# A change to a kernel

A Trainium2 kernel in raw Bass. Each change is traced through the code before it is run; then its result is given, and at the end why.

## The inputs

From the reference program:

~~~python
kernel_name = 'mk_xattn_ffn_d1_seqx_r8_71bc03'
~~~

The reference program's inputs, by name, type and shape:

~~~text
x: float32 [16, 128, 128]
ctx_1024: float32 [16, 128, 128]
L0_xattn_Wq: float32 [8, 64]
L0_xattn_bq: float32 [64]
L0_xattn_Wk: float32 [8, 64]
L0_xattn_bk: float32 [64]
L0_xattn_Wv: float32 [8, 64]
L0_xattn_bv: float32 [64]
L0_xattn_Wo: float32 [1024, 128]
L0_xattn_bo: float32 [128]
L0_ffn_router_w: float32 [128, 8]
L0_ffn_wv: float32 [8, 128, 512]
L0_ffn_sv: float32 [8, 1, 512]
L0_ffn_w: float32 [8, 128, 512]
L0_ffn_s: float32 [8, 1, 512]
L0_ffn_w1: float32 [8, 512, 128]
L0_ffn_s1: float32 [8, 1, 128]
~~~

## The kernel

This version passes the check below. Parts that the changes do not touch are left out, as marked.

~~~python
from contextlib import ExitStack
import concourse.bass as bass
from concourse import mybir
ALU = mybir.AluOpType
ACT = mybir.ActivationFunctionType
AX_X = mybir.AxisListType.X
F32 = mybir.dt.float32
I32 = mybir.dt.int32
U32 = mybir.dt.uint32
P = 128
NT = 16
G = 4
NG = NT // G
H = 16
HD = 8
DK = 64
E = 8
F = 512
FC = F // P
TOP = 2
ROWW = P + 2
TOKENS = NT * P
REGION = TOKENS + P
TILES = (TOP * TOKENS + E * (P - 1)) // P
SPARE = TOP * G
assert SPARE >= TILES - TOP * TOKENS // P
EARLY_G = NG // 2
EARLY = -(-(TOP * TOKENS * EARLY_G // NG - E * (P - 1)) // P)
LEFT = TILES - EARLY
assert REGION % P == 0
ROWS = E * REGION + SPARE * P
NOWHERE = 1 << 20
XB = 12
EPS = 1e-5
SCALE = DK ** -0.5
def xattn_moe_kernel(nc, x, ctx, Wq, bq, Wk, bk, Wv, bv, Wo, bo, router_w, wv, sv, w, s, w1, s1, out):
    stack = ExitStack()
    with stack:
        def sb(name, shape, dt=F32):
            return stack.enter_context(nc.sbuf_tensor(name, shape, dt))
        def sem(name):
            return stack.enter_context(nc.semaphore(name))
        bank = [stack.enter_context(nc.psum_tensor(f"bank{i}", [P, 512], F32)) for i in range(8)]
        halves = {"at": 256}
        def in_bank7(*shape):
            many = 1
            for n in shape:
                many *= n
            at = slice(halves["at"], halves["at"] + many)
            halves["at"] += many
            assert halves["at"] <= 512
            if len(shape) == 1:
                return bank[7][:, at]
            return bank[7][:, at].rearrange("p (a b) -> p a b", a=shape[0])
        expert_col, best = in_bank7(G, E), in_bank7(G)
        r_sum, r_inv, place = in_bank7(G), in_bank7(G), in_bank7(TOP, G)
        routed = nc.dram_tensor("routed", [ROWS, ROWW], F32, kind="Internal").ap()
        expert_out = nc.dram_tensor("expert_out", [TOP * TOKENS, P], F32, kind="Internal").ap()
        ident = sb("ident", [P, P])
        ones = sb("ones", [P, P])
        before = sb("before", [P, P])
# ... lines 62 to 83 left out
        out_biasT = sb("out_biasT", [P, HD])
        q_proj = sb("q_proj", [P, HD + 1, H])
        wq_sum = sb("wq_sum", [DK, 1])
        o_proj = sb("o_proj", [P, P])
        router = sb("router", [P, E])
        x_sb = sb("x_sb", [P, NT, P])
        ctx_sb = sb("ctx_sb", [P, NT, P])
        ctx_ig = sb("ctx_ig", [P, NT, HD, H])
        stats = sb("stats", [P, NT, 6])
        mv = sb("mv", [P, NT, 2])
        rstd = sb("rstd", [P, NT])
        shift = sb("shift", [P, NT])
        vtmp = sb("vtmp", [P, NT])
        xn = sb("xn", [P, 2, P])
        xnT = sb("xnT", [P, G, P])
        qk = sb("qk", [P, 2, HD, H * H])
        neg_max = sb("neg_max", [P, 2, H])
        scoresT = sb("scoresT", [P, 2, P])
        shifted = sb("shifted", [P, 2, H, H])
        probs = sb("probs", [P, 2, H, H])
        rowsum = sb("rowsum", [P, 2, H])
        rowinv = sb("rowinv", [P, 2, H])
        pv = sb("pv", [P, 2, H, H, HD])
        zT = sb("zT", [P, 2, P])
        mv2 = sb("mv2", [P, NT, 2])
        vtmp2 = sb("vtmp2", [P, G])
        centre2 = sb("centre2", [P, G])
        root_p = sb("root_p", [P, G])
        sum2 = sb("sum2", [P, NT])
        squares = sb("squares", [P, 2, P])
        rstd2 = sb("rstd2", [P, G])
# ... lines 115 to 160 left out
        got = [pv[:, g // 2, (g % 2) * HD:(g % 2 + 1) * HD, :, :].rearrange("p g h i -> p (g h i)")
               for g in range(NG)]
        fin = qk[:, :, :, :].rearrange("p a (q i) s -> p (a q) (i s)", q=2)
        ld_small, ld_wo, ld_bo, ld_router, ld_sv = (sem(n) for n in (
            "ld_small", "ld_wo", "ld_bo", "ld_router", "ld_sv"))
        ld_x = [sem(f"ld_x{g}") for g in range(NG)]
        ld_ctx = [sem(f"ld_ctx{g}") for g in range(NG)]
        ld_wv, ld_wg, ld_gs, ld_w1, ld_s1 = (sem(n) for n in ("ld_wv", "ld_wg", "ld_gs", "ld_w1", "ld_s1"))
        pool_set = sem("pool_set")
        setup_pe, setup_dve, setup_step = sem("setup_pe"), sem("setup_dve"), sem("setup_step")
        ln1_mv, ln1_rstd, ln1_shift = sem("ln1_mv"), sem("ln1_rstd"), sem("ln1_shift")
        ln1_eps, ln1_centre = sem("ln1_eps"), sem("ln1_centre")
        ln1_stats = sem("ln1_stats")
        ctx_turned = sem("ctx_turned")
        xn_ready, xnT_psum, xnT_ready = sem("xn_ready"), sem("xnT_psum"), sem("xnT_ready")
        q_psum, qk_ready = sem("q_psum"), sem("qk_ready")
        sT_psum, sT_ready = sem("sT_psum"), sem("sT_ready")
        s_psum, max_ready, s_shifted = sem("s_psum"), sem("max_ready"), sem("s_shifted")
        p_ready, sum_ready, inv_ready, p_normed = (sem(n) for n in ("p_ready", "sum_ready", "inv_ready", "p_normed"))
        pv_pool, pv_dve = sem("pv_pool"), sem("pv_dve")
        zT_psum, zT_ready, o_psum, x2_ready = (sem(n) for n in ("zT_psum", "zT_ready", "o_psum", "x2_ready"))
        sv_ready, bias_psum = sem("sv_ready"), sem("bias_psum")
        w1_scaled = sem("w1_scaled")
        mean2_ready = sem("mean2_ready")
        mv2_ready, eps2_ready, rstd2_ready, centre2_ready, shift2_ready = (
            sem(n) for n in ("mv2_ready", "eps2_ready", "rstd2_ready", "centre2_ready", "shift2_ready"))
        xn2_ready, carry_ready, meta_ready = sem("xn2_ready"), sem("carry_ready"), sem("meta_ready")
        rows_ready, xn2T_psum, xn2T_ready, logits_psum = (
            sem(n) for n in ("rows_ready", "xn2T_psum", "xn2T_ready", "logits_psum"))
        logits_shifted, logits_exp, picked_ready, gates_ready, rank_psum, pos_ready = (
            sem(n) for n in ("logits_shifted", "logits_exp", "picked_ready", "gates_ready", "rank_psum", "pos_ready"))
        route_step = sem("route_step")
        scattered = [[sem(f"scattered{g}_{b}") for b in range(2)] for g in range(NG)]
        counts_psum, counts_read, table_step, early_ready, table_ready, spared = (
            sem(n) for n in ("counts_psum", "counts_read", "table_step", "early_ready", "table_ready", "spared"))
        ends_ready, pool_table, left_ready = sem("ends_ready"), sem("pool_table"), sem("left_ready")
        prefilled = [sem(f"prefilled{g}") for g in range(NG)]
        xs_loaded = [sem(f"xs_loaded{b}") for b in range(XB)]
        y_sent = [sem(f"y_sent{b}") for b in range(XB)]
        xsT_psum, xsT_ready, gate_psum, val_psum = (
            sem(n) for n in ("xsT_psum", "xsT_ready", "gate_psum", "val_psum"))
        g_tile_ready, v_tile_ready = sem("g_tile_ready"), sem("v_tile_ready")
        act_ready, hid_ready, y_psum, yo_ready = (sem(n) for n in ("act_ready", "hid_ready", "y_psum", "yo_ready"))
        CHUNKS = [(0, 4), (4, 4), (8, 4), (12, 3), (15, 1)]
        got_rows = [sem(f"got_rows{n}") for n in range(len(CHUNKS))]
        pair_sum, fin_ready, stored = sem("pair_sum"), sem("fin_ready"), sem("stored")
        POOL_SET, EPS_SET = 17, 8
        SHARES = {3: 4, 6: 8, 7: 6, 10: 8, 11: 6}
        assert sum(SHARES.values()) == E * FC
        AHEAD = 2
        POOL_KEYS = 11
        NORM, LOGITS, PLACES = 6, 7, 8
        EARLY_TABLE = EARLY_G * G + 3
        POOL_TILES = NT - 2
        def sends(n):
            return {9: 2, 10: 3, 11: 5, 12: G * TOP} if n < EARLY_G - 1 else {9: 2, 11: G * TOP}
        def tile_at(g, j, lag):
            t = g * G + (AHEAD + j - lag)
            if isinstance(t, int) and not 0 <= t < NT:
                return None
            return t, (AHEAD + j - lag) % 2
        def quarter_of(j, lag):
            return (AHEAD + j - lag) % G
        def q_bank(b):
            return bank[1 + 4 * b]
        def group_at(g, j, lag):
            if (AHEAD + j - lag) % G:
                return None
            n = g + (AHEAD + j - lag) // G
            return None if isinstance(n, int) and not 0 <= n < NG else (n,)
        def picked_at(n):
            return picked_of[n % 2][:, :, 1:].rearrange("p e t -> p t e")
        def carry_at(n):
            return picked_of[n % 2][:, :, 0]
        def set_of(n):
            return (0, 1, 0, 2)[n]
        def second_on(t):
            return not isinstance(t, int) or t >= 2
        def first_on(t):
            return not isinstance(t, int) or t >= 1
        STEADY = range(-G, NT - AHEAD)
        def got_of(t0, many):
            return got[t0 // G][:, t0 % G * TOP * P:(t0 % G + many) * TOP * P].rearrange("p (t n) -> p t n", t=many)
        def values(eng, t, b, g0, g1):
            many = g1 - g0
            keys = ctx_sb[:, t, :].rearrange("p (g i) -> p g i", g=H)
            return eng.tensor_tensor(pv[:, b, g0:g1, :, :],
                                     probs[:, b, :, g0:g1].rearrange("p h g -> p g h").unsqueeze(3).to_broadcast([P, many, H, HD]),
                                     keys[:, g0:g1, :].unsqueeze(2).to_broadcast([P, many, H, HD]), ALU.mult)
        def landed(eng, n):
            for half in scattered[n]:
                eng.wait_ge(half, 16 * G * TOP // 2)
        full = (TILES - 3) // XB
        assert TILES - 3 == full * XB
        def ffn_steps(eng, ffn, first):
            for k in range(first, XB):
                ffn(0, k)
            with eng.Fori(1, full) as i:
                for k in range(XB):
                    ffn(i, k)
            for k in range(2):
                ffn(full, k)
        def y_bank(t, c):
            return bank[5] if isinstance(t, int) and t == 1 else bank[5 + c % 2]
        def ffn_tile(i, k, ahead, stages):
            if ahead not in stages:
                return None
            c = 1 + k + ahead
            if isinstance(i, int) and not 0 <= i * XB + c < TILES:
                return None
            return i * XB + c, c, i
        def uses(i, c):
            return i + (c // XB + 1)
        def experts_of(eng, table, at, many):
            table(eng.tensor_tensor_scan(tile_end[:, :], ones[:, 0:E], n_tiles[:, :], 0.0, ALU.mult, ALU.add))
            table(eng.tensor_tensor(passed[:, 0:many, :], tile_no[:, 0:many, :],
                                    tile_end[:, :].unsqueeze(1).to_broadcast([P, many, E]), ALU.is_ge))
            table(eng.tensor_reduce(tile_e[:, at], passed[:, 0:many, :], AX_X, ALU.add))
            table(eng.tensor_scalar(w_off[:, at], tile_e[:, at], float(E - 1), float(F), ALU.min, ALU.mult))
            table(eng.tensor_scalar(s_off[:, at], tile_e[:, at], float(E - 1), float(P), ALU.min, ALU.mult))
        def jumps_of(eng, table, at, many):
            table(eng.tensor_tensor(jumps[:, 0:many, :], passed[:, 0:many, :],
                                    jump[:, :].unsqueeze(1).to_broadcast([P, many, E]), ALU.mult))
            table(eng.tensor_reduce(tile_row[:, at], jumps[:, 0:many, :], AX_X, ALU.add))
        twice = lambda w: w.unsqueeze(1).to_broadcast([w.shape[0], 2, DK])
        SMALL = ((q9[0:HD, :], Wq), (k9[0:HD, :], Wk), (q9[HD:HD + 1, :], bq.unsqueeze(0)),
                 (v9[0:HD, :].rearrange("p (a v) -> p a v", a=2), twice(Wv)), (k9[HD:HD + 1, :], bk.unsqueeze(0)),
                 (v9[HD:HD + 1, :].rearrange("p (a v) -> p a v", a=2), twice(bv.unsqueeze(0))))
        with nc.Block() as block:
            @block.sync
            def _(sp):
# ... lines 292 to 310 left out
                def load(i, c):
                    if not (isinstance(i, int) and i == 0):
                        sp.wait_ge(y_sent[c], 16 * i)
                    r0 = sp.value_load(row_off[0:1, bass.ds(i * XB + c, 1)], min_val=0, max_val=ROWS - P)
                    sp.dma_start(xs[:, c, :], routed[bass.ds(r0, P), :]).then_inc(xs_loaded[c], 16)
                blocks = routed[0:E * REGION, :].rearrange("(e q) w -> e q w", e=E)
                for n in range(NG):
                    rows = blocks[:, n * G * P:(n + 1) * G * P, :].rearrange("e (p r) w -> p e (r w)", p=P)
                    sp.dma_start(rows, pad_rows[:, :, :].rearrange("p r w -> p (r w)").unsqueeze(1).to_broadcast([P, E, G * ROWW])).then_inc(
                        prefilled[n], 16)
                sp.wait_ge(early_ready, 1)
# ... lines 322 to 350 left out
            def _(pool):
                last_row, last_dest = pool.to_reg(ROWS - 1), pool.to_reg(TOP * TOKENS - 1)
                steps = [0]
                def built(ins):
                    steps[0] += 1
                    ins.then_inc(pool_set, 1)
                    pool.wait_ge(pool_set, steps[0])
# ... lines 358 to 384 left out
                def spare_tile(n):
                    r0 = E * REGION + n * P
                    pool.dma_start(routed[r0:r0 + P, :], pad_rows[:, 0, :]).then_inc(spared, 16)
# ... lines 388 to 400 left out
                def second_rstd(n, first=0, end=G, done=None):
                    done = n + 1 if done is None else done
                    at, of = slice(n * G + first, n * G + end), slice(first, end)
                    pool.wait_ge(mv2_ready, n * G + end)
                    pool.tensor_tensor(vtmp2[:, of], mv2[:, at, 1], eps[:, of], ALU.add).then_inc(eps2_ready, 1)
                    pool.wait_ge(eps2_ready, done)
                    pool.tensor_tensor(rstd2[:, of], vtmp2[:, of], minus_half[:, of], ALU.pow).then_inc(rstd2_ready, 1)
                    pool.tensor_tensor(centre2[:, of], mv2[:, at, 0], root_p[:, of], ALU.mult).then_inc(centre2_ready, 1)
                    pool.wait_ge(rstd2_ready, done)
                    pool.wait_ge(centre2_ready, done)
                    pool.tensor_tensor(shift2[:, of], centre2[:, of], rstd2[:, of], ALU.mult).then_inc(shift2_ready, 1)
# ... lines 412 to 445 left out
                def table(ins):
                    done[0] += 1
                    ins.then_inc(pool_table, 1)
                    pool.wait_ge(pool_table, done[0])
# ... lines 450 to 466 left out
                def left_table():
                    table(pool.tensor_scalar(early_end[:, 1:], tile_end[:, :], float(EARLY), None, ALU.min))
                    table(pool.tensor_tensor(early[:, 0:E], early_end[:, 1:], early_end[:, 0:E], ALU.subtract))
                    table(pool.tensor_scalar(jump_left[:, :], early[:, 1:], float(P), float(REGION), ALU.mult, ALU.add))
                    pool.tensor_scalar(left_no[:, :], tile_no[:, 0:LEFT, 0], early[:, 0:1], None,
                                       ALU.add).then_inc(left_ready, 1)
# ... lines 473 to 481 left out
                for t in range(TILES):
# ... lines 483 to 485 left out
                    pool.indirect_dma_start(
                        out=expert_out[:, :],
                        out_offset=bass.IndirectOffsetOnAxis(ap=xs_i[:, t % XB, P:P + 1], axis=0),
                        in_=yo[:, t % XB, :], in_offset=None,
                        bounds_check=last_dest, oob_is_err=False).then_inc(y_sent[t % XB], 16)
            @block.scalar
            def _(act):
# ... lines 493 to 498 left out
                act.dma_start(wo_sb[:, :, :], Wo.rearrange("(c p) n -> p c n", p=P)).then_inc(ld_wo, 16)
                act.dma_start(out_bias[HD:HD + 1, :], bo.unsqueeze(0)).then_inc(ld_bo, 16)
                act.dma_start(sv_rows[:, :], sv.rearrange("e a (c p) -> (e a c) p", p=P)).then_inc(ld_sv, 16)
                act.dma_start(router[:, :], router_w).then_inc(ld_router, 16)
                def turn(g):
                    at = slice(g * G, g * G + G)
                    act.wait_ge(ld_ctx[g], 16)
                    nc.scalar.copy(ctx_ig[:, at, :, :],
                                   ctx_sb[:, at, :].rearrange("p t (h i) -> p t i h", h=H)).then_inc(ctx_turned, 1)
                def load_gelu():
                    nc.scalar.activation(pause_act[:, :], eps[:, 0:1], ACT.Gelu_apprx_tanh)
                def step(g, j):
# ... lines 511 to 518 left out
                    if a := tile_at(g, j, 0):
                        t, b = a
                        act.wait_ge(sT_psum, t + 1)
                        if first_on(t):
                            act.wait_ge(s_psum, t)
                        nc.scalar.copy(scoresT[:, :, :].rearrange("p c t -> p (c t)"),
                                       bank[2][:, 0:2 * P]).then_inc(sT_ready, 1)
                    for n, turns in enumerate(((-1, 0), (-1, 3), (0, 0), (0, 1))):
                        if (g, j) == turns:
                            turn(n)
                    if a := group_at(g, j, LOGITS):
                        turned(a[0])
                    if a := group_at(g, j, PLACES):
                        logits_exponentials(a[0])
                        rows_but_gates(a[0])
                    if a := tile_at(g, j, -2):
                        t, b = a
                        act.wait_ge(xnT_psum, t + 1)
                        if t >= G:
                            act.wait_ge(s_psum, t - (G - 1))
                        nc.scalar.copy(xnT[:, quarter_of(j, -2), :], bank[0][:, 0:P]).then_inc(xnT_ready, 1)
                    if g * G + j in SHARES:
                        value_scales(g * G + j)
                    if a := group_at(g, j, NORM):
                        normed(a[0], 0, G // 2)
                    if a := tile_at(g, j, 2):
                        z_turned(a[0])
                    if a := tile_at(g, j, -3):
                        first_normed(a[0])
                    if a := group_at(g, j, PLACES):
                        gates_in(a[0])
                def value_scales(now):
                    if now == min(SHARES):
                        act.wait_ge(ld_w1, 16)
                        act.wait_ge(sv_ready, 1)
                    first = sum(SHARES[n] for n in SHARES if n < now)
                    for c in range(first, first + SHARES[now]):
                        chunk = w1_sb[:, c * P:c * P + P]
                        nc.scalar.activation(chunk, chunk, ACT.Copy, scale=sv_col[:, c:c + 1]).then_inc(w1_scaled, 1)
                def first_normed(t):
                    if t % G == 0:
                        act.wait_ge(ln1_shift, t // G + 1)
                    if second_on(t):
                        act.wait_ge(xnT_psum, t - 1)
                    nc.scalar.activation(xn[:, t % 2, :], x_sb[:, t, :], ACT.Identity, scale=rstd[:, t:t + 1],
                                         bias=shift[:, t:t + 1]).then_inc(xn_ready, 1)
                def z_turned(t):
                    if t == 0:
                        act.wait_ge(bias_psum, 1)
                        nc.scalar.copy(bias_col[:, :], bank[6][:, 64:65])
                    act.wait_ge(zT_psum, t + 1)
                    if second_on(t):
                        act.wait_ge(o_psum, t - 1)
                    nc.scalar.copy(zT[:, t % 2, :], bank[4][:, 0:P]).then_inc(zT_ready, 1)
                def residual(t):
                    act.wait_ge(o_psum, t + 1)
                    nc.scalar.activation(x_sb[:, t, :], bank[4][:, P:2 * P], ACT.Copy,
                                         accum_out=sum2[:, t:t + 1]).then_inc(x2_ready, 1)
                def second_mean(t):
                    act.wait_ge(x2_ready, t + 1)
                    nc.scalar.activation(mv2[:, t, 0:1], sum2[:, t:t + 1], ACT.Copy,
                                         scale=-float(P) ** -1.5).then_inc(mean2_ready, 1)
                def second_squares(t):
                    act.wait_ge(mean2_ready, t + 1)
                    nc.scalar.activation(squares[:, t % 2, :], x_sb[:, t, :], ACT.Square, scale=float(P) ** -0.5,
                                         bias=mv2[:, t, 0:1], accum_out=mv2[:, t, 1:2]).then_inc(mv2_ready, 1)
                def gates_in(n):
                    rows, gates = rows_of[set_of(n)], gates_of[set_of(n)]
                    act.wait_ge(gates_ready, n + 1)
                    nc.scalar.copy(rows[:, :, :, P + 1], gates[:, :, :]).then_inc(meta_ready, 1)
                def exponentials(t):
                    act.wait_ge(s_shifted, t + 1)
                    if second_on(t):
                        act.wait_ge(pv_pool, t - 1)
                        act.wait_ge(pv_dve, t - 1)
                    nc.scalar.activation(probs[:, t % 2, :, :], shifted[:, t % 2, :, :], ACT.Exp).then_inc(p_ready, 1)
                def normed(n, first=0, end=G, done=None):
                    act.wait_ge(shift2_ready, n + 1 if done is None else done)
                    act.wait_ge(rows_ready, (n + 1) * TOP)
                    act.wait_ge(xn2T_psum, n + 1)
                    for m in range(first, end):
                        t = n * G + m
                        nc.scalar.activation(xn2[:, m, :], x_sb[:, t, :], ACT.Identity, scale=rstd2[:, m:m + 1],
                                             bias=shift2[:, m:m + 1]).then_inc(xn2_ready, 1)
                def turned(n):
                    act.wait_ge(xn2T_psum, n + 2)
                    act.wait_ge(logits_psum, n + 1)
                    nc.scalar.copy(xn2T[:, :, :].rearrange("p t n -> p (t n)"), bank[6][:, :]).then_inc(xn2T_ready, 1)
                def rows_but_gates(n):
                    act.wait_ge(xn2_ready, n * G + G)
                    rows = rows_of[set_of(n)]
                    rows_i = rows[:, :, :, :].bitcast(I32)
                    if n == 2:
                        landed(act, 0)
                    for k in range(TOP):
                        nc.scalar.copy(rows[:, :, k, 0:P], xn2[:, :, :]).then_inc(rows_ready, 1)
                    nc.scalar.copy(rows_i[:, :, :, P], dest[:, bass.ds(n * G, G), :]).then_inc(meta_ready, 1)
                def logits_exponentials(n):
                    act.wait_ge(logits_shifted, n + 1)
                    nc.scalar.activation(r3[:, :, :], r2[:, :, :], ACT.Exp).then_inc(logits_exp, 1)
                def value_weights(t, c):
                    if isinstance(t, int) and t == 0:
                        act.wait_ge(early_ready, 1)
                        act.wait_ge(ld_wv, 16)
                    if isinstance(t, int) and t == EARLY:
                        act.wait_ge(table_ready, 1)
                    at = act.value_load(w_off[0:1, bass.ds(t, 1)], min_val=0, max_val=(E - 1) * F)
                    if second_on(t):
                        act.wait_ge(val_psum, t - 1)
                    nc.scalar.copy(v_tile[:, c % 2, :], v_sb[:, bass.ds(at, F)]).then_inc(v_tile_ready, 1)
                def rows_turned(t, c):
                    act.wait_ge(xsT_psum, t + 1)
                    nc.scalar.copy(xsT[:, c % 2, :], bank[0][:, 0:P]).then_inc(xsT_ready, 1)
                def gelu(t, c):
                    act.wait_ge(gate_psum, t + 1)
                    if second_on(t):
                        act.wait_ge(hid_ready, t - 1)
                    nc.scalar.activation(act_sb[:, c % 2, :], bank[1 + c % 2][:, :],
                                         ACT.Gelu_apprx_tanh).then_inc(act_ready, 1)
                def ffn(i, k):
                    if a := ffn_tile(i, k, 2, (2,)):
                        value_weights(*a[:2])
                        rows_turned(*a[:2])
                    if a := ffn_tile(i, k, 1, (1,)):
                        gelu(*a[:2])
# ... lines 644 to 691 left out
            def _(pe):
                pe.sem_inc(logits_psum, 1)
                pe.sem_inc(xn2T_psum, 1)
                def keep_warm(many):
                    for _ in range(many):
                        nc.tensor.matmul(bank[7][:, 0:P], ident[:, :], ident[:, :], start=True, stop=True)
# ... lines 698 to 701 left out
                nc.tensor.transpose(bank[0][0:DK, 16:17 + HD], k9[:, :], ident[0:HD + 1, 0:HD + 1])
                nc.tensor.transpose(bank[0][:, 32:33 + HD], v9[:, :], ident[0:HD + 1, 0:HD + 1]).then_inc(setup_pe, 1)
                keep_warm(6)
                pe.wait_ge(setup_dve, 1)
                nc.tensor.matmul(bank[1][:, 0:HD + 1], qT_rep[:, :, :].rearrange("p h i -> p (h i)"), kT[:, :],
                                 start=True, stop=True)
                nc.tensor.matmul(bank[1][:, 16:17 + HD], bq_rep[:, :], kT[:, :], start=True, stop=True).then_inc(setup_pe, 1)
                keep_warm(4)
                pe.wait_ge(setup_dve, 2)
                def value_product():
                    pe.wait_ge(ld_sv, 16)
                    nc.tensor.transpose(bank[6][:, 0:E * FC], sv_rows[:, :], ident[0:E * FC, 0:E * FC])
                    pe.wait_ge(ld_wo, 16)
                    many = 2 * HD + 1
                    for c in range(HD):
                        mm = nc.tensor.matmul(bank[4][:, c * many:(c + 1) * many], wo_sb[:, c, :], wv2[:, :],
                                              start=True, stop=True)
                    mm.then_inc(setup_pe, 1)
                def value_turned():
                    pe.wait_ge(setup_dve, 4)
                    nc.tensor.transpose(bank[7][:, 0:P], o_projT[:, :], ident[:, :])
                    nc.tensor.transpose(bank[7][0:HD, P:2 * P], out_biasT[:, :], ident[:, :]).then_inc(setup_pe, 1)
                def step(g, j):
                    t_now = g * G + j
                    if a := tile_at(g, j, -1):
                        t, b = a
                        pe.wait_ge(xnT_ready, t + 1)
                        if second_on(t):
                            pe.wait_ge(qk_ready, t - 1)
                        elif t == 0:
                            pe.wait_ge(setup_dve, 3)
                        nc.tensor.matmul(q_bank(b)[:, 0:P], xnT[:, quarter_of(j, -1), :],
                                         q_proj[:, 0:HD, :].rearrange("p i h -> p (i h)"),
                                         start=True, stop=True).then_inc(q_psum, 1)
                    if isinstance(g, int) and (g, j) == (-1, AHEAD):
                        value_product()
                    if a := tile_at(g, j, -2):
                        t, b = a
                        pe.wait_ge(xn_ready, t + 1)
                        if first_on(t):
                            pe.wait_ge(xnT_ready, t)
                        nc.tensor.transpose(bank[0][:, 0:P], xn[:, b, :], ident[:, :]).then_inc(xnT_psum, 1)
                        if isinstance(t, int) and t < 2:
                            keep_warm(2)
                    if a := tile_at(g, j, 0):
                        t, b = a
                        if first_on(t):
                            pe.wait_ge(sT_ready, t)
                        pe.wait_ge(qk_ready, t + 1)
                        for c in range(2):
                            part = bank[2][:, c * P:(c + 1) * P]
                            for i in range(HD):
                                mm = nc.tensor.matmul(part, qk[:, b, i, c * P:(c + 1) * P], ident[:, :],
                                                      start=(i == 0), stop=(i == HD - 1), is_transpose=True)
                        mm.then_inc(sT_psum, 1)
                    if a := group_at(g, j, LOGITS):
                        second_turn(a[0])
                    if a := tile_at(g, j, 0):
                        t, b = a
                        if first_on(t):
                            pe.wait_ge(s_shifted, t)
                        nc.tensor.matmul(bank[3][:, 0:H * H], xnT[:, quarter_of(j, 0), :],
                                         q_proj[:, HD, :].unsqueeze(2).to_broadcast([P, H, H]), start=True, stop=False)
                    if a := group_at(g, j, PLACES):
                        places(a[0])
                    if a := tile_at(g, j, 2):
                        value_sum(a[0])
                    if a := tile_at(g, j, 0):
                        t, b = a
                        pe.wait_ge(sT_ready, t + 1)
                        for c in range(2):
                            mm = nc.tensor.matmul(bank[3][:, c * P:(c + 1) * P], scoresT[:, c, :], ident[:, :],
                                                  start=False, stop=(c == 1), is_transpose=True)
                        mm.then_inc(s_psum, 1)
                    if a := group_at(g, j, LOGITS):
                        router_product(a[0])
                    if a := tile_at(g, j, 2):
                        output_sum(a[0])
                    if t_now == EARLY_TABLE:
                        counts(EARLY_G)
                    if isinstance(g, int) and (g, j) == (-1, 3):
                        value_turned()
                    if isinstance(g, int) and (g, j) == (0, G - 1):
                        pe.wait_ge(ld_router, 16)
                def value_sum(t):
                    if not first_on(t):
                        pe.wait_ge(sv_ready, 1)
                        pe.wait_ge(ld_bo, 16)
                        nc.tensor.matmul(bank[6][:, 64:65], out_bias[:, :], ones[0:HD + 1, 0:1],
                                         start=True, stop=True).then_inc(bias_psum, 1)
                    pe.wait_ge(pv_dve, t + 1)
                    if t < POOL_TILES:
                        pe.wait_ge(pv_pool, t + 1)
                    if first_on(t):
                        pe.wait_ge(x2_ready, t)
                    for key in range(H):
                        if t == NT - 1 and key == H // 2:
                            pe.wait_ge(pv_dve, NT + 1)
                        mm = nc.tensor.matmul(bank[4][:, 0:P], pv[:, t % 2, key, :, :].rearrange("p h i -> p (h i)"), ident[:, :],
                                              start=(key == 0), stop=(key == H - 1), is_transpose=True)
                    mm.then_inc(zT_psum, 1)
                def output_sum(t):
                    pe.wait_ge(zT_ready, t + 1)
                    o = bank[4][:, P:2 * P]
                    nc.tensor.matmul(o, zT[:, t % 2, :], o_proj[:, :], start=True, stop=False)
                    nc.tensor.matmul(o, bias_col[:, :].to_broadcast([P, P]), ident[:, :], start=False, stop=False,
                                     is_transpose=True)
                    nc.tensor.matmul(o, ident[:, :], x_sb[:, t, :], start=False, stop=True).then_inc(o_psum, 1)
                def second_turn(n):
                    pe.wait_ge(xn2T_ready, n + 1)
                    for m in range(G):
                        pe.wait_ge(xn2_ready, n * G + (m + 1))
                        mm = nc.tensor.transpose(bank[6][:, m * P:m * P + P], xn2[:, m, :], ident[:, :])
                    mm.then_inc(xn2T_psum, 1)
                def router_product(n):
                    pe.wait_ge(xn2T_ready, n + 2)
                    pe.wait_ge(pos_ready, n + 1)
                    if n == EARLY_G:
                        pe.wait_ge(counts_read, 1)
                    for m in range(G):
                        mm = nc.tensor.matmul(bank[7][:, m * E:m * E + E], xn2T[:, m, :], router[:, :],
                                              start=True, stop=True)
                    mm.then_inc(logits_psum, 1)
                def places(n):
                    pe.wait_ge(picked_ready, n + 1)
                    rank = bank[7][:, 64:64 + G * E]
                    nc.tensor.matmul(rank, before[:, :], picked_at(n), start=True, stop=False)
                    nc.tensor.matmul(rank, ones[:, :], runs[:, :, 0:G].rearrange("p e t -> p t e"),
                                     start=False, stop=True).then_inc(rank_psum, 1)
                def counts(groups):
                    pe.wait_ge(carry_ready, groups)
                    pe.wait_ge(pos_ready, groups + 1)
                    nc.tensor.matmul(bank[7][:, 128:128 + E], ones[:, :], carry_at(groups), start=True, stop=True).then_inc(counts_psum, 1)
                found = {}
                def weights_of(t):
                    if isinstance(t, int) and t in (0, EARLY):
                        pe.wait_ge(early_ready if t == 0 else table_ready, 1)
                    return pe.value_load(w_off[0:1, bass.ds(t, 1)], min_val=0, max_val=(E - 1) * F)
                def turn_rows(t, c, r):
                    pe.wait_ge(xs_loaded[c % XB], uses(r, c) * 16)
                    if first_on(t):
                        pe.wait_ge(xsT_ready, t)
                    nc.tensor.transpose(bank[0][:, 0:P], xs[:, c % XB, 0:P], ident[:, :]).then_inc(xsT_psum, 1)
                def products(t, c, ahead=True):
                    pe.wait_ge(g_tile_ready, t + 1)
                    pe.wait_ge(v_tile_ready, t + 1)
# ... lines 848 to 850 left out
                    elif t == 0:
                        pe.wait_ge(s_shifted, NT)
                    elif t == 1:
                        pe.wait_ge(x2_ready, NT)
                    for psum, weights, ready in ((bank[1 + c % 2], g_tile, gate_psum), (bank[3 + c % 2], v_tile, val_psum)):
                        for n in range(FC):
                            mm = nc.tensor.matmul(psum[:, n * P:n * P + P], weights[:, c % 2, n * P:n * P + P],
                                                  xsT[:, c % 2, :], start=True, stop=True)
                        mm.then_inc(ready, 1)
                    if ahead:
                        found[c] = weights_of(t)
                def down(t, c):
# ... lines 863 to 872 left out
                    for n in range(FC):
                        mm = nc.tensor.matmul(y_bank(t, c)[:, 0:P], hid[:, c % 2, n * P:n * P + P],
                                              w1_sb[:, bass.ds(y_at + n * P, P)], start=(n == 0), stop=(n == FC - 1))
                    mm.then_inc(y_psum, 1)
                def ffn(i, k):
                    if a := ffn_tile(i, k, 2, (2,)):
                        turn_rows(*a)
                    if a := ffn_tile(i, k, 1, (1,)):
                        products(*a[:2], ahead=k + 1 < XB)
                    if a := ffn_tile(i, k, 0, (0,)):
                        down(*a[:2])
# ... lines 884 to 914 left out
            def _(dve):
                v = nc.vector
                chain = [0]
                def small(ins):
                    chain[0] += 1
                    ins.then_inc(setup_step, 1)
                    dve.wait_ge(setup_step, chain[0])
# ... lines 922 to 927 left out
                def statistics(g):
                    dve.wait_ge(ld_x[g], 16)
                    for t in range(g * G, g * G + G):
                        v.bn_stats(stats[:, t, :], x_sb[:, t, :]).then_inc(ln1_stats, 1)
                    for t in range(g * G, g * G + G):
                        dve.wait_ge(ln1_stats, t + 1)
                        v.bn_aggr(mv[:, t, :], stats[:, t, :]).then_inc(ln1_mv, 1)
# ... lines 935 to 952 left out
                v.scalar_tensor_tensor(q_proj[:, :, :], bank[1][:, 16:17 + HD].unsqueeze(2).to_broadcast([P, HD + 1, H]),
                                       SCALE / P, q_proj[:, :, :], ALU.mult, ALU.add).then_inc(setup_dve, 1)
                for n in range(1, 2):
                    statistics(n)
                def projection_parts():
                    dve.wait_ge(setup_pe, 3)
                    parts = bank[4][:, 0:HD * (2 * HD + 1)].rearrange("p (c n) -> p c n", c=HD)
                    v.tensor_copy(o_projT[:, :].rearrange("p (c n) -> p c n", c=HD), parts[:, :, 0:2 * HD])
                    v.tensor_copy(out_biasT[:, :], parts[:, :, 2 * HD]).then_inc(setup_dve, 1)
                def output_projection():
                    dve.wait_ge(setup_pe, 4)
                    v.tensor_copy(out_bias[0:HD, :], bank[7][0:HD, P:2 * P])
                    v.tensor_copy(expert_col, expert_no[:, :, :])
                    v.tensor_copy(o_proj[:, :], bank[7][:, 0:P])
                    v.tensor_copy(sv_col[:, :], bank[6][:, 0:E * FC]).then_inc(sv_ready, 1)
                CHAIN = 15
                def step(g, j):
                    if a := tile_at(g, j, 0):
                        t, b = a
                        if isinstance(t, int) and t in (0, G):
                            dve.wait_ge(ctx_turned, 1 if t == 0 else NG)
                        dve.wait_ge(q_psum, t + 1)
                        if second_on(t):
                            dve.wait_ge(sT_psum, t - 1)
                        v.tensor_tensor(qk[:, b, :, :].rearrange("p i (h g) -> p i h g", h=H),
                                        q_bank(b)[:, 0:P].rearrange("p (i h) -> p i h", i=HD).unsqueeze(3).to_broadcast([P, HD, H, H]),
                                        ctx_ig[:, t, :, :].unsqueeze(2).to_broadcast([P, HD, H, H]),
                                        ALU.mult).then_inc(qk_ready, 1)
                    if a := tile_at(g, j, 1):
                        if a[0] == 0:
# ... lines 983 to 998 left out
                def maximum(t):
                    b = t % 2
                    dve.wait_ge(s_psum, t + 1)
                    scores = bank[3][:, 0:H * H].rearrange("p (h g) -> p h g", h=H)
                    v.tensor_reduce(neg_max[:, b, :], scores, AX_X, ALU.max, negate=True).then_inc(max_ready, 1)
                    dve.wait_ge(max_ready, t + 1)
                    if second_on(t):
                        dve.wait_ge(p_ready, t - 1)
                    v.tensor_tensor(shifted[:, b, :, :], scores,
                                    neg_max[:, b, :].unsqueeze(2).to_broadcast([P, H, H]), ALU.add).then_inc(s_shifted, 1)
                def value_share(t, first=POOL_KEYS, end=H):
                    dve.wait_ge(p_normed, t + 1)
                    if second_on(t):
                        dve.wait_ge(zT_psum, t - 1)
                    values(v, t, t % 2, first, end).then_inc(pv_dve, 1)
                def normalise(t):
                    b = t % 2
                    dve.wait_ge(p_ready, t + 1)
                    v.tensor_reduce(rowsum[:, b, :], probs[:, b, :, :], AX_X, ALU.add).then_inc(sum_ready, 1)
                    dve.wait_ge(sum_ready, t + 1)
                    v.reciprocal(rowinv[:, b, :], rowsum[:, b, :]).then_inc(inv_ready, 1)
                    dve.wait_ge(inv_ready, t + 1)
                    v.tensor_tensor(probs[:, b, :, :], probs[:, b, :, :],
                                    rowinv[:, b, :].unsqueeze(2).to_broadcast([P, H, H]), ALU.mult).then_inc(p_normed, 1)
                def wide(x):
                    return x.unsqueeze(2).to_broadcast
# ... lines 1025 to 1051 left out
                def positions(n):
# ... lines 1053 to 1059 left out
                    v.tensor_tensor(slot_of[:, :, :, :], pick[:, :, :, :],
                                    rank.unsqueeze(1).to_broadcast([P, TOP, G, E]), ALU.mult).then_inc(route_step, 1)
                    dve.wait_ge(route_step, n * CHAIN + 12)
                    v.reciprocal(r_inv, r_sum).then_inc(route_step, 1)
# ... lines 1064 to 1070 left out
                def table(ins):
                    tab[0] += 1
                    ins.then_inc(table_step, 1)
                    dve.wait_ge(table_step, tab[0])
                in_bank = bank[7][:, 128:128 + E]
                most = EARLY_G * G
                def early_counts():
                    dve.wait_ge(counts_psum, 1)
                    v.tensor_tensor(over[:, :, 0:most], in_bank.unsqueeze(2).to_broadcast([P, E, most]),
                                    tile_edges[:, :, 1:most + 1], ALU.is_ge).then_inc(counts_read, 1)
                    dve.wait_ge(counts_read, 1)
                    table(v.tensor_reduce(n_tiles[:, :], over[:, :, 0:most], AX_X, ALU.add))
                    table(v.tensor_tensor_scan(tile_end[:, :], ones[:, 0:E], n_tiles[:, :], 0.0, ALU.mult, ALU.add))
                    v.tensor_tensor(marks[:, 0, :, :], tile_no[:, 0:EARLY, :],
                                    tile_end[:, :].unsqueeze(1).to_broadcast([P, EARLY, E]), ALU.is_ge).then_inc(ends_ready, 1)
                late = slice(EARLY, TILES)
                def late_tiles():
                    dve.wait_ge(counts_psum, 2)
                    dve.wait_ge(left_ready, 1)
                    table(v.tensor_tensor(over[:, :, :], in_bank.unsqueeze(2).to_broadcast([P, E, NT]),
                                          tile_edges[:, :, :], ALU.is_gt))
                    table(v.tensor_reduce(n_tiles[:, :], over[:, :, :], AX_X, ALU.add))
                    table(v.scalar_tensor_tensor(jump[:, :], n_tiles[:, :], -float(P), jump_left[:, :], ALU.mult, ALU.add))
                    table(v.tensor_tensor(n_tiles[:, :], n_tiles[:, :], early[:, 0:E], ALU.subtract))
                def late_experts():
                    experts_of(v, table, late, LEFT)
                def late_rows():
                    jumps_of(v, table, late, LEFT)
                    v.scalar_tensor_tensor(row_off[:, late], left_no[:, :], float(P), tile_row[:, late],
                                           ALU.mult, ALU.add).then_inc(table_ready, 1)
                def gate_weights(t, c):
                    if isinstance(t, int) and t == 0:
                        dve.wait_ge(early_ready, 1)
                        dve.wait_ge(ld_wg, 16)
                        dve.wait_ge(ld_gs, 16)
                    at = dve.value_load(w_off[0:1, bass.ds(t, 1)], min_val=0, max_val=(E - 1) * F)
                    if second_on(t):
                        dve.wait_ge(gate_psum, t - 1)
                    v.tensor_tensor(g_tile[:, c % 2, :], g_sb[:, bass.ds(at, F)], g_scale[:, bass.ds(at, F)],
                                    ALU.mult).then_inc(g_tile_ready, 1)
                def hidden(t, c):
                    dve.wait_ge(val_psum, t + 1)
                    dve.wait_ge(act_ready, t + 1)
                    if second_on(t):
                        dve.wait_ge(y_psum, t - 1)
                    v.tensor_tensor(hid[:, c % 2, :], bank[3 + c % 2][:, :], act_sb[:, c % 2, :],
                                    ALU.mult).then_inc(hid_ready, 1)
                def gated(t, c):
                    if isinstance(t, int) and t == 0:
                        dve.wait_ge(ld_s1, 16)
                    off = dve.value_load(s_off[0:1, bass.ds(t, 1)], min_val=0, max_val=(E - 1) * P)
                    dve.wait_ge(y_psum, t + 1)
                    v.scalar_tensor_tensor(yo[:, c % XB, :], y_bank(t, c)[:, 0:P], xs[:, c % XB, P + 1:P + 2],
                                           s1_sb[:, bass.ds(off, P)], ALU.mult, ALU.mult).then_inc(yo_ready, 1)
                def ffn(i, k):
                    if a := ffn_tile(i, k, 2, (2,)):
                        gate_weights(*a[:2])
                    if a := ffn_tile(i, k, 1, (1,)):
                        hidden(*a[:2])
                    if a := ffn_tile(i, k, 0, (0,)):
                        gated(*a[:2])
# ... lines 1132 to 1164 left out
                for n, (t0, many) in enumerate(CHUNKS):
# ... lines 1166 to 1168 left out
                    part = fin[:, t0 // G, first:first + many * P].rearrange("p (t d) -> p t d", t=many)
                    v.tensor_tensor(part, two[:, :, 0, :], two[:, :, 1, :], ALU.add).then_inc(pair_sum, 1)
                    dve.wait_ge(pair_sum, n + 1)
                    at = x_sb[:, t0:t0 + many, :]
                    v.tensor_tensor(at, at, part, ALU.add).then_inc(fin_ready, 1)
_INS = ['x', 'ctx_1024', 'L0_xattn_Wq', 'L0_xattn_bq', 'L0_xattn_Wk', 'L0_xattn_bk', 'L0_xattn_Wv', 'L0_xattn_bv',
        'L0_xattn_Wo', 'L0_xattn_bo', 'L0_ffn_router_w', 'L0_ffn_wv', 'L0_ffn_sv', 'L0_ffn_w', 'L0_ffn_s',
        'L0_ffn_w1', 'L0_ffn_s1']
_OUTS = [((16, 128, 128), 'float32')]
def kernel(**inputs):
# ... lines 1179 to 1184 left out
    for name in _INS:
        a = _np.ascontiguousarray(inputs[name])
        arrays[f"in_{name}_dram"] = a
        args.append(nc.dram_tensor(f"in_{name}_dram", a.shape, _mybir.dt.from_np(a.dtype), kind="ExternalInput").ap())
    for i, (shape, dtype) in enumerate(_OUTS):
        dt = _mybir.dt.from_np(_np.dtype(dtype))
        args.append(nc.dram_tensor(f"out_{i}_dram", shape, dt, kind="ExternalOutput").ap())
# ... lines 1192 to 1196 left out
~~~

## The check

Each version is built for the chip and then run in the instruction-level simulator with its race detector on. The run must end, and the outputs must be finite and agree with the reference within bounds. A version can fail by a data race, a semaphore race, a deadlock, NaN or inf, wrong values, a read of memory that it has not written, or a refusal by the build. The simulator fills memory that was never written with NaN and refuses most reads of bytes that still belong to an earlier tile.

## Change 1, to the kernel above

~~~diff
--- before.py
+++ after.py
@@ -96,6 +96,7 @@
         vtmp = sb("vtmp", [P, NT])
         xn = sb("xn", [P, 2, P])
         xnT = sb("xnT", [P, G, P])
+        key_bias = sb("key_bias", [P, 2, H, H])
         qk = sb("qk", [P, 2, HD, H * H])
         neg_max = sb("neg_max", [P, 2, H])
         scoresT = sb("scoresT", [P, 2, P])
@@ -173,7 +174,7 @@
         ln1_stats = sem("ln1_stats")
         ctx_turned = sem("ctx_turned")
         xn_ready, xnT_psum, xnT_ready = sem("xn_ready"), sem("xnT_psum"), sem("xnT_ready")
-        q_psum, qk_ready = sem("q_psum"), sem("qk_ready")
+        q_psum, qk_ready, key_bias_ready = sem("q_psum"), sem("qk_ready"), sem("key_bias_ready")
         sT_psum, sT_ready = sem("sT_psum"), sem("sT_ready")
         s_psum, max_ready, s_shifted = sem("s_psum"), sem("max_ready"), sem("s_shifted")
         p_ready, sum_ready, inv_ready, p_normed = (sem(n) for n in ("p_ready", "sum_ready", "inv_ready", "p_normed"))
@@ -205,7 +206,7 @@
         got_rows = [sem(f"got_rows{n}") for n in range(len(CHUNKS))]
         pair_sum, fin_ready, stored = sem("pair_sum"), sem("fin_ready"), sem("stored")
         POOL_SET, EPS_SET = 17, 8
-        SHARES = {3: 4, 6: 8, 7: 6, 10: 8, 11: 6}
+        SHARES = {3: 4, 4: 2, 5: 2, 6: 4, 7: 4, 8: 2, 9: 2, 10: 4, 11: 4, 12: 2, 13: 2}
         assert sum(SHARES.values()) == E * FC
         AHEAD = 2
         POOL_KEYS = 11
@@ -545,6 +546,8 @@
                         z_turned(a[0])
                     if a := tile_at(g, j, -3):
                         first_normed(a[0])
+                    if a := tile_at(g, j, -1):
+                        key_biases(*a)
                     if a := group_at(g, j, PLACES):
                         gates_in(a[0])
                 def value_scales(now):
@@ -555,6 +558,11 @@
                     for c in range(first, first + SHARES[now]):
                         chunk = w1_sb[:, c * P:c * P + P]
                         nc.scalar.activation(chunk, chunk, ACT.Copy, scale=sv_col[:, c:c + 1]).then_inc(w1_scaled, 1)
+                def key_biases(t, b):
+                    act.wait_ge(q_psum, t + 1)
+                    if second_on(t):
+                        act.wait_ge(sT_psum, t - 1)
+                    nc.scalar.copy(key_bias[:, b, :, :], q_bank(b)[:, P:P + H].unsqueeze(2).to_broadcast([P, H, H])).then_inc(key_bias_ready, 1)
                 def first_normed(t):
                     if t % G == 0:
                         act.wait_ge(ln1_shift, t // G + 1)
@@ -728,10 +736,11 @@
                         pe.wait_ge(xnT_ready, t + 1)
                         if second_on(t):
                             pe.wait_ge(qk_ready, t - 1)
+                            pe.wait_ge(key_bias_ready, t - 1)
                         elif t == 0:
                             pe.wait_ge(setup_dve, 3)
-                        nc.tensor.matmul(q_bank(b)[:, 0:P], xnT[:, quarter_of(j, -1), :],
-                                         q_proj[:, 0:HD, :].rearrange("p i h -> p (i h)"),
+                        nc.tensor.matmul(q_bank(b)[:, 0:P + H], xnT[:, quarter_of(j, -1), :],
+                                         q_proj[:, :, :].rearrange("p i h -> p (i h)"),
                                          start=True, stop=True).then_inc(q_psum, 1)
                     if isinstance(g, int) and (g, j) == (-1, AHEAD):
                         value_product()
@@ -747,31 +756,30 @@
                         t, b = a
                         if first_on(t):
                             pe.wait_ge(sT_ready, t)
-                        pe.wait_ge(qk_ready, t + 1)
+                        pe.wait_ge(key_bias_ready, t + 1)
                         for c in range(2):
+                            if c == 0:
+                                pe.wait_ge(qk_ready, t + 1)
                             part = bank[2][:, c * P:(c + 1) * P]
                             for i in range(HD):
-                                mm = nc.tensor.matmul(part, qk[:, b, i, c * P:(c + 1) * P], ident[:, :],
-                                                      start=(i == 0), stop=(i == HD - 1), is_transpose=True)
+                                nc.tensor.matmul(part, qk[:, b, i, c * P:(c + 1) * P], ident[:, :],
+                                                 start=(i == 0), stop=False, is_transpose=True)
+                            mm = nc.tensor.matmul(part, key_bias[:, b, c * (H // 2):(c + 1) * (H // 2), :].rearrange("p h g -> p (h g)"),
+                                                  ident[:, :], start=False, stop=True, is_transpose=True)
                         mm.then_inc(sT_psum, 1)
                     if a := group_at(g, j, LOGITS):
                         second_turn(a[0])
-                    if a := tile_at(g, j, 0):
-                        t, b = a
-                        if first_on(t):
-                            pe.wait_ge(s_shifted, t)
-                        nc.tensor.matmul(bank[3][:, 0:H * H], xnT[:, quarter_of(j, 0), :],
-                                         q_proj[:, HD, :].unsqueeze(2).to_broadcast([P, H, H]), start=True, stop=False)
                     if a := group_at(g, j, PLACES):
                         places(a[0])
                     if a := tile_at(g, j, 2):
                         value_sum(a[0])
                     if a := tile_at(g, j, 0):
                         t, b = a
+                        if first_on(t):
+                            pe.wait_ge(s_shifted, t)
                         pe.wait_ge(sT_ready, t + 1)
                         for c in range(2):
-                            mm = nc.tensor.matmul(bank[3][:, c * P:(c + 1) * P], scoresT[:, c, :], ident[:, :],
-                                                  start=False, stop=(c == 1), is_transpose=True)
+                            mm = nc.tensor.transpose(bank[3][:, c * P:(c + 1) * P], scoresT[:, c, :], ident[:, :])
                         mm.then_inc(s_psum, 1)
                     if a := group_at(g, j, LOGITS):
                         router_product(a[0])
~~~

### Trace

1. Hunks in order.
- New SBUF tensor `key_bias` [P, 2, H, H], fp32, 2 KiB per partition.
- New semaphore `key_bias_ready`.
- `SHARES` spread over steps 3 to 13; touches `value_scales`, `w1_sb`, `w1_scaled`.
- ScalarE `step` calls `key_biases(*a)` at lag -1.
- `key_biases`: ScalarE reads `q_bank(b)[:, P:P + H]` (bank 1 or 5), writes `key_bias[:, b]`; waits `q_psum`, `sT_psum`.
- PE q matmul widened from 128 to 144 columns; new wait `key_bias_ready >= t - 1`.
- PE bank 2 group gains a ninth accumulated transpose from `key_bias`; new wait `key_bias_ready >= t + 1`. The bias matmul into bank 3 is removed, its `s_shifted` wait moves down, and the bank 3 matmuls become plain transposes.

2. `SHARES`. Sum: 4+2+2+4+4+2+2+4+4+2+2 = 32 = E·FC, so the assert holds. `STEADY` is `range(-4, 14)`, so step 13 lies inside it. `min(SHARES)` is still 3, so the `ld_w1` and `sv_ready` waits stay at step 3. `first` runs 0, 4, 6, 8, 12, ..., 30, and the last chunk is 31. The `w1_scaled` total is still 32. Its consumer is in left-out lines (`down`).

3. Shapes and legality. `q_proj[:, :, :]` flattens to 9·16 = 144 columns = P + H, under 512, inside one bank. Columns 128 to 143 hold xnT·`q_proj[:, HD, :]`, one value per token and head h. ScalarE may read PSUM and writes fp32 to SBUF. `key_bias[:, b, c*8:(c+1)*8, :]` flattens to 128 columns, matching the `qk` chunk (h g) order, h in 8c..8c+7. `q_proj` row HD is written by the `scalar_tensor_tensor` that raises `setup_dve`, awaited at t = 0 by `pe.wait_ge(setup_dve, 3)`.

4. Values. Before, scores[token, h, g] = bias[token, h] + Σ_i qk. After, the bias is added transposed into bank 2 and returns through `scoresT`; the sum is the same. The bias is constant along g, so the softmax cancels it as well. Bank 2 flags: chunk 0 starts at i = 0, nine accumulations finish, then chunk 1 starts. The Trainium skill, PSUM — Partial Sum Buffer, states that a start clears bits over the bank and leaves data, so finished chunk 0 survives. The bank 3 transposes write disjoint columns and accumulate nothing. Values agree.

5. Step numbering: s = g·G + j, and `tile_at` gives t = s + 2 - lag. PE at step s: q matmul for t = s+3, xn transpose for s+4, bank 2 and bank 3 work for s+2. ScalarE at step s: `scoresT` for s+2, `xnT` for s+4, `first_normed` s+5, `key_biases` s+3. DVE at step s: `qk` for s+2.

6. Does the new wait chain close a cycle? s = -3: PE matmul t = 0 needs `xnT_ready >= 1`, from ScalarE step -4. `q_psum` becomes 1; ScalarE `key_biases(0)` passes, `key_bias_ready` = 1. s = -2: PE q(1), then bank 2 for t = 0 needs `key_bias_ready >= 1` (step -3) and `qk_ready >= 1`. ScalarE `key_biases(1)` needs `q_psum >= 2`, the first PE item of the step. s = -1: q(2) needs `key_bias_ready >= 1`; `key_biases(2)` needs `q_psum >= 3`, `sT_psum >= 1` (PE step -2). Middle, s = 5: q(8) needs `key_bias_ready >= 7` (tile 6, ScalarE step 3); bank 2 for tile 7 needs 8 (ScalarE step 4). Last: `key_biases(15)` at s = 12 gives 16; PE at s = 13 waits for 16. Every new wait points to an earlier step or to the head of the same PE step: no deadlock from these lines.

7. `key_bias` slot reuse. Tile t writes slot t % 2, last read by PE for tile t-2. The final matmul of that group carries `sT_psum`, reaching t-1; `act.wait_ge(sT_psum, t - 1)` closes it. The PE read is covered by `pe.wait_ge(key_bias_ready, t + 1)`. The q matmul overwriting the bank waits `key_bias_ready >= t - 1`, the ScalarE read for tile t-2. `key_bias_ready` has one incrementing engine, with one increment per tile.

8. Removed block. It carried `pe.wait_ge(s_shifted, t)`, now ahead of the bank 3 transposes, still guarding DVE `maximum(t-1)`. It also read `xnT` at lag 0; with it gone, `act.wait_ge(s_psum, t - (G - 1))` is only stricter than needed. The `qk_ready` wait under `c == 0` still precedes the first `qk` read.

9. Two readers of the q bank. Before the change only DVE read `q_bank(b)`. Now ScalarE reads columns 128 to 143 and DVE reads columns 0 to 127 of the same bank, all 128 partitions, so all four quadrants. Is either ordered against the other?
- ScalarE waits: `act.wait_ge(q_psum, t + 1)`, `act.wait_ge(sT_psum, t - 1)`.
- DVE waits: `dve.wait_ge(q_psum, t + 1)`, `dve.wait_ge(sT_psum, t - 1)`, plus `ctx_turned` at t = 0 and 4.
Both are released by identical counts. DVE never waits `key_bias_ready`; ScalarE never waits `qk_ready`.

10. Indirect order, t = 0 (bank 1). ScalarE step -3: `xnT` copy 1, `first_normed(2)`, `key_biases(0)`. DVE waits `ctx_turned >= 1`; `turn(0)` runs at (-1, 0), step -4, before `key_biases(0)`. No order from that. t = 1 (bank 5): `key_biases(1)` is at ScalarE step -2, after `scoresT(0)`, which waited `sT_psum >= 1`, implying `qk(0)` only. DVE `qk(1)` needs `q_psum >= 2`, whose matmul waited `xnT_ready >= 2` from step -3, before `key_biases(1)`. t = 4: `ctx_turned >= 4` comes from `turn(3)` at step 1, issued ahead of `key_biases(4)` in that step, so it orders nothing after it. Middle, t = 8: DVE reaches `qk(8)` at its step 6 after step 5 work: `maximum` of tile 6 or 7. `s_psum >= 8` would follow `scoresT(7)`, at the top of ScalarE step 5, before `key_biases(8)` near its end. The reverse order: `key_biases(8)` has seen at most `sT_psum >= 8`, meaning `qk(7)`. The rest of the DVE `step` is left out. No printed line orders the pair.

11. Consequence. The Trainium skill, PSUM — Partial Sum Buffer, states that any two engines on one bank and quadrant at once raise a collision, a ScalarE read against a VectorE read included, whether columns are shared or disjoint, and that colliding readers get wrong data. The `qk` instruction covers HD·H·H = 2048 elements per partition, so it holds the bank long, and the ScalarE copy is freed by the same `q_psum` count. The pair is an unordered bank conflict from tile 0 onward.

12. End of attention. `products` writes banks 1 and 2 after `s_shifted >= NT`, which follows `sT_psum` 16 and so `key_biases(15)`. Bank 5 in `down` comes later on PE than `pe.wait_ge(key_bias_ready, 16)`. Closed.

13. Weighing. Shapes, values, slot reuse and semaphore counts hold, and no cycle appears. The one fault is the ScalarE read of `q_bank(b)[:, P:P + H]` beside the DVE read of `q_bank(b)[:, 0:P]`, unordered for each tile traced, first on bank 1 at t = 0. The doubt is whether the detector reports a read against a read on disjoint columns. The forecast is a PSUM bank conflict.

Verdict before the run: it fails with a data race (chance of passing: 30 in 100).

### Result

The version failed with a data race.

~~~text
PsumBankConflict: PSUM bank conflict (core 0): Activation READ(bank1) and the earlier DVE READ(bank1) both use PSUM bank 1, partitions 0-31, and nothing orders them: the earlier instruction is DVE instruction #31 and engine Activation is only synchronized with DVE instructions through #22.
Prior Instruction I-4641 : DVE TensorTensor wait:S[q_psum]>=1 out=[dt.float32@qk_set:[[4096, 128], [1, 2048]]] in=[dt.float32@bank1_set:[[512, 128], [1, 128], [0, 16]], dt.float32@ctx_ig_set:[[2048, 128], [16, 8], [0, 16], [1, 16]]] op=AluOpType.mult  update:S[qk_ready]++1
Current Instruction I-959 : ACT TensorCopy wait:S[q_psum]>=1 out=[dt.float32@key_bias_set:[[512, 128], [1, 256]]] in=[dt.float32@bank1_set+128:[[512, 128], [1, 16], [0, 16]]]  update:S[key_bias_ready]++1
~~~

## Trying a fix

Steps 9 to 11 found it: DVE #31 (I-4641, `qk`) and Activation I-959 (`key_bias`) read bank 1 after `q_psum` >= 1, Activation knowing DVE only through #22. The copy needs `qk_ready` >= t + 1; at lag 0, before `scoresT`, that wait closes no circle.

~~~diff
--- before.py
+++ after.py
@@ -520,4 +520,5 @@
                     if a := tile_at(g, j, 0):
                         t, b = a
+                        key_biases(t, b)
                         act.wait_ge(sT_psum, t + 1)
                         if first_on(t):
@@ -547,6 +548,4 @@
                     if a := tile_at(g, j, -3):
                         first_normed(a[0])
-                    if a := tile_at(g, j, -1):
-                        key_biases(*a)
                     if a := group_at(g, j, PLACES):
                         gates_in(a[0])
@@ -561,4 +560,5 @@
                 def key_biases(t, b):
                     act.wait_ge(q_psum, t + 1)
+                    act.wait_ge(qk_ready, t + 1)
                     if second_on(t):
                         act.wait_ge(sT_psum, t - 1)
~~~

`qk_ready` puts every ScalarE read of banks 1 and 5 after the DVE read of that tile, and the next q matmul waits for both. The `scoresT` copy already depended on the same `qk`, so ScalarE gains no new dependency. PE now waits for ScalarE in the same step before bank 2; a left-out wait at the head of the ScalarE step could close a cycle, but likely does not. Counts still end at 16. Chance of passing: 86 in 100.

The patched version passed the check.

The run confirms the patched order in the simulator; it was not run on a chip. The patch cures the fault. It gives up the overlap of the bias copy with `qk`: the copy now stands between `qk` and the bank 2 transposes of its tile. The forecast's "every ScalarE read of banks 1 and 5" is too wide: `gelu` also reads bank 1, behind `gate_psum`. That lag 0 closes no circle rested partly on left-out lines.

## Why change 1 failed

The rule is in the message and in the Trainium skill, PSUM — Partial Sum Buffer: two engines may not use one bank and quadrant at once, even when both read and the columns are disjoint. Before the change `qk` was safe because DVE was the q bank's sole reader during attention. By that page an overlap on a chip ends with status 1004 and mostly wrong reads (not run on a chip).

The trace in hindsight. The forecast of the trace was right, and steps 9 to 11 decided it. Step 12 is right on the order but incomplete in "writes banks 1 and 2 after `s_shifted >= NT`": at t = 0 `products` writes banks 1 and 3; banks 2 and 4 come at t = 1, later on PE and behind `x2_ready >= NT` as well. The first run settles the doubt of step 13: the detector reports read against read on disjoint columns. Step 10's "tile 6 or 7" rested on the left-out part of the DVE `step`, and the failing run shows nothing of tiles after 0. Step 3's `setup_dve` count of 3 also rested on left-out lines. The patched version passed with the reads ordered, which bears the cause out.

To carry over. When a change packs another result into spare columns of a PSUM bank and has a second engine read it on the same quadrants, check that a wait, direct or through other engines, orders the two readers; waiting on the same producer count does not order them.
